# A change to a kernel

A Trainium2 kernel in Tile for eight cores. Each change is traced through the code before it is run; then its result is given, and at the end why.

## The inputs

From the reference program:

~~~python
kernel_name = 'mk_xattn_ffn_d1_seqx_r4_d457e2'
~~~

The reference program's inputs, by name, type and shape, before any split over the cores:

~~~text
x: bfloat16 [4, 512, 512]
ctx_1024: bfloat16 [4, 512, 256]
L0_xattn_Wq: bfloat16 [128, 256]
L0_xattn_bq: bfloat16 [128]
L0_xattn_Wk: bfloat16 [128, 256]
L0_xattn_bk: bfloat16 [128]
L0_ffn_gate_w: bfloat16 [8, 512]
L0_ffn_w_gate: bfloat16 [8, 512, 352]
L0_ffn_w_up: bfloat16 [8, 512, 352]
L0_ffn_w_down: bfloat16 [8, 352, 512]
L0_ffn_sw_gate: bfloat16 [512, 1408]
L0_ffn_sw_up: bfloat16 [512, 1408]
L0_ffn_sw_down: bfloat16 [1408, 512]
L0_ffn_shared_gate_w: bfloat16 [512, 1]
~~~

## The kernel

This version passes the check below.

~~~python
import concourse.bass as bass
import concourse.tile as tile
from concourse import mybir
from concourse.masks import make_identity, make_upper_triangular
from concourse.libnrt import PhysicalAddress
from concourse.replica_groups import get_dma_mask_from_physical, logical_to_physical_core_id
BF = mybir.dt.bfloat16
F32 = mybir.dt.float32
I32 = mybir.dt.int32
ACT = mybir.ActivationFunctionType
ALU = mybir.AluOpType
AX = mybir.AxisListType
ET = mybir.EngineType
CAP = 52
def input_shard_spec():
    ab = ("core_a", "core_b")
    return {
        "x": (ab, "hbm", None),
        "ctx_1024": (ab, None, None),
    }
def kernel(tc, ins, outs):
    nc = tc.nc
    E, I, H, IS, L = 8, 352, 512, 1408, 256
    C = CAP
    x, ctx = ins["x"], ins["ctx_1024"]
    out = outs[0]
    ICH = [(0, 128), (128, 128), (256, 96)]
    with (
        tc.sbuf_pool(name="const", bufs=1) as cp,
        tc.sbuf_pool(name="wts", bufs=1) as wp,
        tc.sbuf_pool(name="work", bufs=2) as kp,
        tc.psum_pool(name="ps", bufs=2) as ps,
        tc.psum_pool(name="psb", bufs=4) as psb,
        tc.psum_pool(name="pso", bufs=1) as pso,
    ):
        ctx_sb = cp.tile([128, 4, 256], BF, name="ctx_sb")
        wqk = cp.tile([128, 2, 256], BF, name="wqk")
        x_sb = cp.tile([128, 2, H], BF, name="x_sb")
        bqk = cp.tile([128, 2], BF, name="bqk")
        gw_sb = cp.tile([9, H], BF, name="gw_sb")
        swg = wp.tile([128, 4, IS], BF, name="swg")
        swu = wp.tile([128, 4, IS], BF, name="swu")
        swd = wp.tile([128, 11, H], BF, name="swd")
        wg = wp.tile([128, E, 4, I], BF, name="wg")
        wu = wp.tile([128, E, 4, I], BF, name="wu")
        wd = wp.tile([128, E, 3, H], BF, name="wd")
        ident = cp.tile([128, 128], BF, name="ident")
        tri = cp.tile([128, 128], BF, name="tri")
        iota = cp.tile([128, E, 64], BF, name="iota")
        ones = cp.tile([128, 1], BF, name="ones")
        bqk_f = cp.tile([128, 2], F32, name="bqk_f")
        nhalf = cp.tile([128, 2], F32, name="nhalf")
        phalf = cp.tile([128, 2], F32, name="phalf")
        scr = cp.tile([128, 1], F32, name="scr")
        wz = cp.tile([128, 128], BF, name="wz")
        ctxT = cp.tile([128, 2, 512], BF, name="ctxT")
        wT = cp.tile([128, 4, 128], BF, name="wT")
        kT = cp.tile([128, 512], BF, name="kT")
        qT = cp.tile([128, 512], BF, name="qT")
        xT = [cp.tile([128, 4, 128], BF, name=f"xT{t}") for t in range(2)]
        dgx = [[cp.tile([128, 128], BF, name=f"dgx{t}{i}") for i in range(2)] for t in range(2)]
        aT = [cp.tile([128, 4, 128], BF, name=f"aT{j}") for j in range(4)]
        x2 = [cp.tile([128, H], F32, name=f"x2_{t}") for t in range(2)]
        x2n = [cp.tile([128, H], BF, name=f"x2n{t}") for t in range(2)]
        x2T = cp.tile([128, 4, L], BF, name="x2T")
        gwT = cp.tile([128, 4, 9], BF, name="gwT")
        selh = [cp.tile([128, 9], BF, name=f"selh{t}") for t in range(2)]
        comb = [cp.tile([128, 9, 1], F32, name=f"comb{t}") for t in range(2)]
        cov = [cp.tile([128, E], BF, name=f"cov{t}") for t in range(2)]
        flag = cp.tile([1, 1 + E], I32, name="flag")
        P = [cp.tile([128, E, 64], BF, name=f"P{t}") for t in range(2)]
        Pw = [cp.tile([128, 4, 2, 64], BF, name=f"Pw{t}") for t in range(2)]
        PT = [cp.tile([128, 4, 128], BF, name=f"PT{t}") for t in range(2)]
        xg = [cp.tile([128, E * 2 * C], BF, name=f"xg{k}") for k in range(4)]
        hT = cp.tile([128, E, 3, 2, 64], BF, name="hT")
        Y = [[cp.tile([128, H], BF, name=f"Y{t}_{q}") for q in range(4)] for t in range(2)]
        hs = [cp.tile([128, L], BF, name=f"hs{c}") for c in range(11)]
        u = [cp.tile([128, H], F32, name=f"u{t}") for t in range(2)]
        pieces = [(0, 0, 256), (0, 256, H), (1, 0, 256), (1, 256, H)]
        y = [cp.tile([128, c1 - c0], BF, name=f"y{i}") for i, (t, c0, c1) in enumerate(pieces)]
        recv = [cp.tile([128, 7, c1 - c0], BF, name=f"recv{i}") for i, (t, c0, c1) in enumerate(pieces)]
        def tps(srcs, rows=128, pool=None, name="p_b"):
            if pool is None:
                pt = ps.tile([128, len(srcs), 128], BF, name="pt", tag="tp")
            else:
                pt = pool.tile([128, len(srcs), 128], BF, name=name)
            for i, s in enumerate(srcs):
                nc.tensor.transpose(pt[:, i, :rows], s, ident[:rows, :rows])
            return pt[:, :, :rows]
        def warm(n, pool):
            w = ps.tile([128, 128], F32, name="pt", tag="tp") if pool is ps else pool.tile([128, 128], F32, name="acc0")
            for _ in range(n):
                nc.tensor.matmul(w[:], wz[:], wz[:], start=True, stop=True)
        with tc.manual_schedule(engines={ET.PE, ET.DVE, ET.Activation, ET.Pool, ET.SP}):
            nc.sync.dma_start(out=ctx_sb[:], in_=ctx[0].rearrange("(j p) c -> p j c", p=128))
            nc.sync.dma_start(out=wqk[:, 0, :], in_=ins["L0_xattn_Wq"][:, :])
            nc.sync.dma_start(out=wqk[:, 1, :], in_=ins["L0_xattn_Wk"][:, :])
            nc.sync.dma_start(out=x_sb[:], in_=x[0].rearrange("(t p) h -> p t h", p=128))
            nc.sync.dma_start(out=bqk[:, 0:1], in_=ins["L0_xattn_bq"].rearrange("(p o) -> p o", o=1))
            nc.sync.dma_start(out=bqk[:, 1:2], in_=ins["L0_xattn_bk"].rearrange("(p o) -> p o", o=1))
            nc.sync.dma_start(out=gw_sb[0:8, :], in_=ins["L0_ffn_gate_w"][:, :])
            nc.sync.dma_start(out=gw_sb[8:9, :], in_=ins["L0_ffn_shared_gate_w"].rearrange("h o -> o h"))
            sg_v = ins["L0_ffn_sw_gate"].rearrange("(k p) i -> p k i", p=128)
            su_v = ins["L0_ffn_sw_up"].rearrange("(k p) i -> p k i", p=128)
            for c0, c1 in ((0, 640), (640, IS)):
                nc.sync.dma_start(out=swg[:, :, c0:c1], in_=sg_v[:, :, c0:c1])
                nc.sync.dma_start(out=swu[:, :, c0:c1], in_=su_v[:, :, c0:c1])
            for e in range(E):
                nc.sync.dma_start(out=wg[:, e], in_=ins["L0_ffn_w_gate"][e].rearrange("(k p) i -> p k i", p=128))
                nc.sync.dma_start(out=wu[:, e], in_=ins["L0_ffn_w_up"][e].rearrange("(k p) i -> p k i", p=128))
                nc.sync.dma_start(out=wd[:, e, 0:2, :], in_=ins["L0_ffn_w_down"][e, 0:256].rearrange("(k p) h -> p k h", p=128))
                nc.sync.dma_start(out=wd[0:96, e, 2, :], in_=ins["L0_ffn_w_down"][e, 256:352])
            nc.sync.dma_start(out=swd[:], in_=ins["L0_ffn_sw_down"].rearrange("(k p) h -> p k h", p=128))
            nc.vector.memset(wz[:], 0.0)
            make_identity(nc, ident[:])
            nc.gpsimd.memset(nhalf[:], -0.5)
            nc.vector.memset(phalf[:], 0.5)
            nc.vector.memset(scr[:], 0.0)
            nc.vector.memset(ones[:], 1.0)
            for t in range(2):
                nc.vector.memset(selh[t][:, 8:9], 0.5)
            nc.scalar.activation(scr[:], scr[:], ACT.Exp)
            make_upper_triangular(nc, tri[:], val=2.0, diag=False)
            nc.gpsimd.iota(iota[:], pattern=[[0, E], [1, 64]], base=-256, channel_multiplier=0,
                           allow_small_or_imprecise_dtypes=True)
            nc.gpsimd.memset(iota[:, :, C:64], 1024.0)
            nc.gpsimd.memset(hT[:], 0.0)
            warm(22, pso)
            def ctx_t(h):
                return tps([ctx_sb[:, j, c * 128:(c + 1) * 128] for c in range(2) for j in (2 * h, 2 * h + 1)])
            def ctx_out(h, copy, p):
                copy(ctxT[:, :, h * 256:h * 256 + 256].rearrange("p c (j q) -> p c j q", j=2), p.rearrange("p (c j) q -> p c j q", c=2))
            def w_t(w):
                p = tps([wqk[:, w, c * 128:(c + 1) * 128] for c in range(2)], pool=psb)
                nc.vector.tensor_copy(wT[:, 2 * w:2 * w + 2, :], p)
            ctx_out(0, nc.scalar.copy, ctx_t(0))
            w_t(1)
            ctx_out(1, nc.vector.tensor_copy, ctx_t(1))
            w_t(0)
            sm = kp.tile([128, 2], F32, name="sm")
            sqo = kp.tile([128, 512], BF, name="sqo")
            nc.scalar.activation(sqo[:], x_sb[:, 0, :], ACT.Identity, accum_out=sm[:, 0:1])
            nc.scalar.activation(sqo[:], x_sb[:, 0, :], ACT.Square, accum_out=sm[:, 1:2])
            nc.vector.tensor_copy(bqk_f[:], bqk[:])
            pk = psb.tile([128, 512], F32, name="p_b")
            pq0 = psb.tile([128, 512], F32, name="p_b")
            pq = psb.tile([128, 512], F32, name="p_b")
            for h in range(2):
                hsl = slice(h * 256, h * 256 + 256)
                for c in range(2):
                    nc.tensor.matmul(pk[:, hsl], wT[:, 2 + c, :], ctxT[:, c, hsl], start=(c == 0), stop=(c == 1))
            for p, lo, hi in ((pq0, 0, 128), (pq, 128, 512)):
                for c in range(2):
                    nc.tensor.matmul(p[:, lo:hi], wT[:, c, :], ctxT[:, c, lo:hi], start=(c == 0), stop=(c == 1))
            nc.scalar.activation(kT[:], pk[:], ACT.Identity, bias=bqk_f[:, 1:2])
            mv1 = [kp.tile([128, 2], F32, name=f"mva{t}") for t in range(2)]
            ve1 = kp.tile([128, 2], F32, name="ve1")
            sd1 = kp.tile([128, 2], F32, name="sd1")
            rs1 = kp.tile([128, 2], F32, name="rs1")
            sdh = kp.tile([128, 2], BF, name="sdh")
            sdl = kp.tile([128, 2], F32, name="sdl")
            nm1 = kp.tile([128, 2], F32, name="nm1")
            sta = kp.tile([128, 6], F32, name="sta")
            nc.vector.tensor_scalar_mul(nm1[:, 0:1], sm[:, 0:1], -1.0 / H)
            nc.vector.tensor_scalar_mul(mv1[0][:, 0:1], sm[:, 0:1], 1.0 / H)
            nc.vector.tensor_scalar(mv1[0][:, 1:2], sm[:, 1:2], 1.0 / H, 1e-5, ALU.mult, ALU.add)
            nc.vector.tensor_scalar_add(qT[:, 0:128], pq0[:, 0:128], bqk_f[:, 0:1])
            nc.vector.scalar_tensor_tensor(ve1[:, 0:1], mv1[0][:, 0:1], nm1[:, 0:1], mv1[0][:, 1:2], ALU.mult, ALU.add)
            nc.vector.bn_stats(sta[:], x_sb[:, 1, :])
            def std1(t):
                ts = slice(t, t + 1)
                nc.gpsimd.tensor_tensor(sd1[:, ts], ve1[:, ts], phalf[:, 0:1], ALU.pow)
                nc.gpsimd.tensor_copy(sdh[:, ts], sd1[:, ts])
                nc.gpsimd.tensor_sub(sdl[:, ts], sd1[:, ts], sdh[:, ts])
                nc.gpsimd.tensor_scalar_mul(dgx[t][0][:], ident[:], sd1[:, ts])
                nc.gpsimd.tensor_scalar_mul(dgx[t][1][:], ident[:], sdl[:, ts])
            std1(0)
            pxT = [tps([x_sb[:, t, k * 128:(k + 1) * 128] for k in range(4)], pool=(None, pso)[t], name="acc1") for t in range(2)]
            nc.scalar.activation(qT[:, 128:512], pq[:, 128:512], ACT.Identity, bias=bqk_f[:, 0:1])
            nc.scalar.copy(xT[0][:], pxT[0])
            sc = []
            for j in range(4):
                p = psb.tile([128, 512], F32, name="p_b")
                nc.tensor.matmul(p[:], qT[:, j * 128:(j + 1) * 128], kT[:], start=True, stop=True)
                sc.append(p)
            pg = tps([gw_sb[:, k * 128:(k + 1) * 128] for k in range(4)], rows=9)
            ex = [kp.tile([128, 512], BF, name=f"ex{j}") for j in range(4)]
            zs = [kp.tile([128, 1], F32, name=f"z{j}") for j in range(4)]
            dgs = [kp.tile([128, 128], BF, name=f"dg{j}") for j in range(4)]
            nms = [kp.tile([128, 1], F32, name=f"nm{j}") for j in range(4)]
            def rowmax(j):
                nc.vector.reduce_max(nms[j][:], sc[j][:], axis=AX.X, negate=True)
                nc.scalar.activation(ex[j][:], sc[j][:], ACT.Exp, bias=nms[j][:], accum_out=zs[j][:])
            rz = [kp.tile([128, 1], F32, name=f"rz{j}") for j in range(4)]
            def recip(j):
                nc.vector.reciprocal(rz[j][:], zs[j][:])
            def diag(j):
                nc.vector.tensor_scalar_mul(dgs[j][:], ident[:], rz[j][:])
            pa = [None] * 4
            def a_t(j):
                if j == 3:
                    pa[3] = [pa3a, pa3b]
                    ph = pa[3]
                else:
                    pa[j] = ps.tile([128, 4, 128], F32, name="pt", tag="tp") if j else pa0
                    ph = [pa[j][:, 0:2, :], pa[j][:, 2:4, :]]
                for k in range(4):
                    nc.tensor.matmul(ph[k // 2][:, k % 2, :], ex[j][:, k * 128:(k + 1) * 128], dgs[j][:], start=True, stop=True)
            pa0 = psb.tile([128, 4, 128], F32, name="p_b")
            pa3a = psb.tile([128, 2, 128], F32, name="p_b")
            at01 = psb.tile([128, 2, 128], F32, name="p_b")
            pa3b = psb.tile([128, 2, 128], F32, name="p_b")
            at = [[None, None], [None, None]]
            def fl(t, h):
                return at[t][h][:].rearrange("p j q -> p (j q)")
            def at_x(t, h, pool):
                at[t][h] = at01 if (t, h) == (0, 1) else pool.tile([128, 2, 128], F32, name=f"acc{t}" if pool is pso else "p_b")
                for i in range(2):
                    nc.tensor.matmul(fl(t, h), dgx[t][i][:], x_sb[:, t, h * 256:h * 256 + 256], start=(i == 0), stop=False)
            def attn(j, t):
                for k in range(4):
                    nc.tensor.matmul(at[t][j // 2][:, j % 2, :], xT[t][:, k, :], aT[j][:, k, :], start=False, stop=(j % 2 == 1 and k == 3))
            sts = [kp.tile([128, 2, 6], F32, name=f"stb{t}") for t in range(2)]
            mvb = kp.tile([128, 2, 2], F32, name="mvb")
            ve5 = kp.tile([128, 2], F32, name="ve5")
            veb = kp.tile([128, 2], F32, name="veb")
            rsb = kp.tile([128, 2], F32, name="rsb")
            nmr = kp.tile([128, 2], F32, name="nmr")
            def x2_stats(t, h):
                nc.vector.bn_stats(sts[t][:, h, :], fl(t, h))
            def x2_copy(t, h):
                nc.scalar.activation(x2[t][:, h * 256:h * 256 + 256], fl(t, h), ACT.Identity,
                                     bias=nm1[:, t:t + 1], scale=rs1[:, t:t + 1])
            def x2_rstd(t):
                nc.vector.bn_aggr(mvb[:, t, :], sts[t][:])
                nc.gpsimd.tensor_tensor(veb[:, t:t + 1], mvb[:, t, 1:2], ve5[:, t:t + 1], ALU.add)
                nc.gpsimd.tensor_tensor(rsb[:, t:t + 1], veb[:, t:t + 1], nhalf[:, 0:1], ALU.pow)
            rowmax(0)
            nc.vector.bn_aggr(mv1[1][:], sta[:])
            rowmax(1)
            nc.vector.tensor_scalar_add(ve1[:, 1:2], mv1[1][:, 1:2], 1e-5)
            rowmax(2)
            std1(1)
            nc.gpsimd.tensor_tensor(rs1[:], ve1[:], nhalf[:], ALU.pow)
            rowmax(3)
            recip(0)
            recip(1)
            at_x(0, 0, pso)
            at_x(0, 1, psb)
            nc.vector.tensor_copy(gwT[:], pg)
            diag(0)
            a_t(0)
            diag(1)
            a_t(1)
            recip(2)
            diag(2)
            a_t(2)
            recip(3)
            nc.scalar.copy(aT[0][:], pa[0][:])
            diag(3)
            a_t(3)
            attn(0, 0)
            nc.vector.tensor_copy(aT[1][:], pa[1][:])
            nc.scalar.copy(aT[2][:], pa[2][:])
            nc.vector.tensor_copy(aT[3][:, 2:4, :], pa[3][1][:])
            nc.scalar.copy(aT[3][:, 0:2, :], pa[3][0][:])
            nc.scalar.activation(scr[:], scr[:], ACT.Silu)
            nc.vector.tensor_copy(xT[1][:], pxT[1])
            for j in range(1, 4):
                attn(j, 0)
            at_x(1, 0, pso)
            at_x(1, 1, psb)
            for j in range(4):
                attn(j, 1)
            x2c = [kp.tile([128, H], BF, name=f"x2c{t}") for t in range(2)]
            dg2 = [kp.tile([128, 128], BF, name=f"dgr{t}") for t in range(2)]
            def x2_scale(t):
                nc.vector.tensor_scalar_mul(dg2[t][:], ident[:], rsb[:, t:t + 1])
            def x2_neg(t):
                nc.vector.tensor_scalar_mul(nmr[:, t:t + 1], mvb[:, t, 0:1], -1.0)
            def x2_cent(t, h):
                nc.scalar.activation(x2c[t][:, h * 256:h * 256 + 256], fl(t, h), ACT.Identity, bias=nmr[:, t:t + 1])
            x2_stats(0, 0)
            nc.vector.tensor_scalar_mul(ve5[:], ve1[:], 1e-5)
            x2_stats(0, 1)
            x2_rstd(0)
            x2_neg(0)
            for t in range(2):
                nc.vector.scalar_tensor_tensor(nm1[:, t:t + 1], mv1[t][:, 0:1], -1.0, rs1[:, t:t + 1], ALU.mult, ALU.mult)
            x2_cent(0, 0)
            x2_cent(0, 1)
            x2_copy(0, 1)
            x2_stats(1, 0)
            x2_scale(0)
            x2_stats(1, 1)
            x2_rstd(1)
            x2_neg(1)
            warm(4, ps)
            def gu_sh(c, p, t0, t1):
                for w, W in enumerate((swg, swu)):
                    for k in range(4):
                        nc.tensor.matmul(p[:, w, t0:t1], W[:, k, c * 128:(c + 1) * 128], x2T[:, k, t0:t1],
                                         start=(k == 0), stop=(k == 3))
            def act_sh(c, p):
                s = kp.tile([128, L], BF, name="s_g", bufs=4)
                nc.scalar.activation(s[:], p[:, 0, :], ACT.Silu)
                nc.vector.tensor_mul(hs[c][:], s[:], p[:, 1, :])
            thp, m8s = [], []
            def router_a(t):
                p = ps.tile([128, 9], F32, name="pt", tag="tp")
                for k in range(4):
                    nc.tensor.matmul(p[:], x2T[:, k, t * 128:(t + 1) * 128], gwT[:, k, :], start=(k == 0), stop=(k == 3))
                m8 = kp.tile([128, 8], F32, name=f"m8{t}")
                nc.vector.max(m8[:], p[:, 0:8])
                nc.vector.tensor_scalar(selh[t][:, 0:8], p[:, 0:8], m8[:, 1:2], 0.5, ALU.is_ge, ALU.mult)
                nb = kp.tile([128, 1], F32, name=f"nb{t}")
                nc.vector.tensor_scalar(nb[:], m8[:, 0:1], m8[:, 1:2], -0.5, ALU.add, ALU.mult)
                th = kp.tile([128, 9], F32, name=f"th{t}")
                nc.scalar.activation(th[:, 0:8], p[:, 0:8], ACT.Tanh, bias=nb[:])
                nc.scalar.activation(th[:, 8:9], p[:, 8:9], ACT.Tanh, scale=0.5)
                thp.append(th)
            def router_b(t):
                pos = ps.tile([128, E], F32, name="pt", tag="tp")
                nc.tensor.matmul(pos[:], tri[:], selh[t][:, 0:8], start=True, stop=True)
                pm = kp.tile([128, E, 1], BF, name=f"pm{t}")
                nc.vector.scalar_tensor_tensor(pm[:, :, 0], selh[t][:, 0:8], -512.0, pos[:], ALU.mult, ALU.add)
                nc.vector.tensor_tensor(P[t][:], iota[:], pm[:].broadcast_to([128, E, 64]), ALU.is_equal)
                nc.vector.scalar_tensor_tensor(comb[t][:, :, 0], thp[t][:], 1.0, selh[t][:], ALU.add, ALU.mult)
                nc.vector.scalar_tensor_tensor(cov[t][:], pos[:], C - 0.5, comb[t][:, 0:8, 0], ALU.is_ge, ALU.mult)
            pc = [psb.tile([128, 2, L], F32, name="p_b") for _ in range(3)]
            def x2_t(t):
                for h in range(2):
                    p = ps.tile([128, 2, 128], F32, name="pt", tag="tp")
                    for k in range(2):
                        nc.tensor.matmul(p[:, k, :], x2c[t][:, (2 * h + k) * 128:(2 * h + k + 1) * 128], dg2[t][:], start=True, stop=True)
                    (nc.scalar.copy if h else nc.vector.tensor_copy)(x2T[:, 2 * h:2 * h + 2, t * 128:(t + 1) * 128], p[:])
            x2_t(0)
            nc.vector.tensor_scalar(x2c[1][:, 0:256], fl(1, 0), mvb[:, 1, 0:1], None, ALU.subtract)
            x2_cent(1, 1)
            x2_copy(1, 1)
            x2_scale(1)
            router_a(0)
            gu_sh(0, pc[0], 0, 128)
            gu_sh(1, pc[1], 0, 128)
            x2_t(1)
            gu_sh(2, pc[2], 0, 128)
            router_a(1)
            for t in range(2):
                nc.gpsimd.tensor_scalar_mul(x2n[t][:], x2c[t][:], rsb[:, t:t + 1])
            gu_sh(0, pc[0], 128, L)
            act_sh(0, pc[0])
            gu_sh(1, pc[1], 128, L)
            act_sh(1, pc[1])
            router_b(0)
            gu_sh(2, pc[2], 128, L)
            act_sh(2, pc[2])
            def shared_gu(c):
                p = psb.tile([128, 2, L], F32, name="p_b")
                gu_sh(c, p, 0, L)
                act_sh(c, p)
            shared_gu(3)
            router_b(1)
            shared_gu(4)
            for t in range(2):
                pw4 = P[t][:].rearrange("p (q r) s -> p q r s", r=2)
                cb4 = comb[t][:, 0:8, :].rearrange("p (q r) o -> p q r o", r=2)
                for r in range(2):
                    nc.gpsimd.tensor_mul(Pw[t][:, :, r ^ t, :], pw4[:, :, r, :], cb4[:, :, r, :].broadcast_to([128, 4, 64]))
            def gather(t, k):
                p = psb.tile([128, E, C], F32, name="p_b")
                nc.tensor.matmul(p[:], x2n[t][:, k * 128:(k + 1) * 128], P[t][:, :, 0:C], start=True, stop=True)
                xv = xg[k][:].rearrange("p (q r) -> p q r", q=4)
                pv = p[:].rearrange("p (q r) s -> p q r s", r=2)
                if t == 0:
                    nc.scalar.copy(xv[:, :, 0:C], pv[:, :, 0, :])
                    nc.vector.tensor_copy(xv[:, :, 3 * C:4 * C], pv[:, :, 1, :])
                else:
                    (nc.scalar.copy if k % 2 else nc.vector.tensor_copy)(
                        xv[:, :, C:3 * C].rearrange("p q (r s) -> p q r s", r=2), pv)
            for i, c in enumerate(range(5, 11)):
                for j in ((0,), (1, 2), (3,), (4, 5), (6,), (7,))[i]:
                    gather(j // 4, j % 4)
                shared_gu(c)
            x2_copy(0, 0)
            x2_copy(1, 0)
            pf = ps.tile([1, 2, E], F32, name="pt", tag="tp")
            for t in range(2):
                nc.tensor.matmul(pf[:, t, :], ones[:], cov[t][:], start=True, stop=True)
            fm = kp.tile([1, 1 + E], F32, name="fm")
            nc.vector.reduce_max(fm[:, 0:1], pf[:].rearrange("p t e -> p (t e)"), axis=AX.X)
            nc.vector.reduce_max(fm[:, 1:1 + E], pf[:].rearrange("p t e -> p e t"), axis=AX.X)
            nc.vector.tensor_scalar(flag[:], fm[:], 0.0, None, ALU.is_gt)
            def down(e):
                p = ps.tile([128, H], F32, name="pt", tag="tp")
                for i, (o, m) in enumerate(ICH):
                    nc.tensor.matmul(p[:], hT[:m, e, i, :, :].rearrange("p a s -> p (a s)"), wd[:m, e, i, :],
                                     start=(i == 0), stop=(i == 2))
                a = e % 2
                nc.scalar.copy(Y[a][e // 2][0:64, :], p[0:64, :])
                nc.vector.tensor_copy(Y[1 - a][e // 2][64:128, :], p[64:128, :])
            for e in range(E):
                for i, (o, m) in enumerate(ICH):
                    p = psb.tile([128, 2, 2 * C], F32, name="p_b")
                    for w, W in enumerate((wg, wu)):
                        for k in range(4):
                            nc.tensor.matmul(p[:m, w, :], W[:, e, k, o:o + m], xg[k][:, e * 2 * C:(e + 1) * 2 * C],
                                             start=(k == 0), stop=(k == 3))
                    s = kp.tile([128, 2, C], BF, name="s_e", bufs=4)
                    nc.scalar.activation(s[:m], p[:m, 0, :].rearrange("p (a s) -> p a s", a=2), ACT.Silu)
                    nc.vector.tensor_mul(hT[:m, e, i, :, 0:C], s[:m], p[:m, 1, :].rearrange("p (a s) -> p a s", a=2))
                if e == 0:
                    for t in range(2):
                        p = tps([Pw[t][:, q].rearrange("p r s -> p (r s)") for q in range(4)])
                        nc.vector.tensor_copy(PT[t][:], p)
                else:
                    down(e - 1)
            def shared_down(i, lo, hi):
                t, c0, c1 = pieces[i]
                if lo == 0:
                    sh[i] = pso.tile([128, 256], F32, name=f"acc{i % 2}")
                for c in range(lo, hi):
                    nc.tensor.matmul(sh[i][:], hs[c][:, t * 128:(t + 1) * 128], swd[:, c, c0:c1], start=(c == 0), stop=(c == 10))
            sh = [None] * 4
            shared_down(0, 0, 3)
            down(E - 1)
            shared_down(0, 3, 11)
        fv = nc.values_load(flag[0:1, 0:1], min_val=0, max_val=1)
        with tc.If(fv != 0, preferred_fallthrough_block=False):
            with tc.For_i(0, E, 1) as e:
                fe = nc.values_load(flag[0:1, bass.ds(e + 1, 1)], min_val=0, max_val=1)
                with tc.If(fe != 0):
                    es = bass.ds(e, 1)
                    p = ps.tile([128, L], F32, name="pt", tag="tp")
                    for t in range(2):
                        nc.tensor.matmul(p[:, t * 128:(t + 1) * 128], cov[t][:, es].broadcast_to([128, 128]), ident[:],
                                         start=True, stop=True)
                    cb = kp.tile([128, L], BF, name="cb")
                    nc.scalar.copy(cb[:], p[:])
                    acc = [psb.tile([128, 512], F32, name="p_b") for t in range(2)]
                    for i, (o, m) in enumerate(ICH):
                        p = psb.tile([128, 2, L], F32, name="p_b")
                        for w, W in enumerate((wg, wu)):
                            for k in range(4):
                                nc.tensor.matmul(p[:m, w, :], W[:, es, k, o:o + m].rearrange("p a m -> p (a m)"), x2T[:, k, :],
                                                 start=(k == 0), stop=(k == 3))
                        s = kp.tile([128, L], BF, name="s_g", bufs=4)
                        nc.scalar.activation(s[:m], p[:m, 0, :], ACT.Silu)
                        h0 = kp.tile([128, L], BF, name="h0")
                        nc.vector.tensor_mul(h0[:m], s[:m], p[:m, 1, :])
                        h1 = kp.tile([128, L], BF, name="h1")
                        nc.vector.tensor_mul(h1[:m], h0[:m], cb[:m])
                        for t in range(2):
                            nc.tensor.matmul(acc[t][:], h1[:m, t * 128:(t + 1) * 128], wd[:m, es, i, :].rearrange("p a h -> p (a h)"),
                                             start=(i == 0), stop=(i == 2))
                    for t in range(2):
                        nc.vector.tensor_add(x2[t][:], acc[t][:], x2[t][:])
        ov = out.rearrange("b (s t p) h -> t p (b s) h", s=2, t=2)
        with tc.collective(replica_groups=[list(range(8))], shared_outs=[r[:] for r in recv], sems=9) as tcc:
            for i, (t, c0, c1) in enumerate(pieces):
                cs = slice(c0, c1)
                if i > 0:
                    shared_down(i, 0, 11)
                moe = psb.tile([128, c1 - c0], F32, name="p_b")
                for q in range(4):
                    nc.tensor.matmul(moe[:], PT[t][:, q, :], Y[t][q][:, cs], start=(q == 0), stop=(q == 3))
                nc.vector.scalar_tensor_tensor(u[t][:, cs], sh[i][:], comb[t][:, 8, :], x2[t][:, cs], ALU.mult, ALU.add)
                nc.vector.tensor_add(y[i][:], moe[:], u[t][:, cs])
                for arm in tc.SwitchCoreId([ET.Pool, ET.SP, ET.Activation], n=128):
                    rank = arm.logical % 8
                    root = logical_to_physical_core_id(arm.logical - rank, arm.node_id_4, trn_type="TRN2")
                    groups = ((1, 3, nc.sync), (3, 7, nc.sync), (7, 8, nc.scalar)) if i == 3 else ((1, 7, nc.sync), (7, 8, nc.scalar))
                    if rank == 0:
                        if i == 0:
                            tcc.wait_entry_barrier(synchronizes=[recv[0][:]])
                        nc.scalar.dma_start(out=ov[t][:, 0, cs], in_=y[i][:])
                        for g, (r0, r1, eng) in enumerate(groups):
                            total = 0
                            for r in range(r0, r1):
                                src = logical_to_physical_core_id(arm.logical + r, arm.node_id_4, trn_type="TRN2")
                                total += bin(get_dma_mask_from_physical(src, root)).count("1")
                            part = recv[i][:, r0 - 1:r1 - 1, :]
                            tcc.wait_inc(tcc.sems[2 * i + g], total, acquire=[part])
                            eng.dma_start(out=ov[t][:, r0:r1, cs], in_=part)
                    else:
                        pa = PhysicalAddress.from_phys(root)
                        tcc.remote_dma(recv[i][:, rank - 1, :], y[i][:], remote_sem=tcc.sems[2 * i + (rank >= 7) + (rank >= 3 and i == 3)], pid=pa.pnc, routing_id=pa.rid,
                                       dma_engine_mask=get_dma_mask_from_physical(arm.pa.phys, root))
~~~

## The check

Each version is built for the chip and then run in the instruction-level simulator with its race detector on. The run must end, and the outputs must be finite and agree with the reference within bounds. A version can fail by a data race, a semaphore race, a deadlock, NaN or inf, wrong values, a read of memory that it has not written, or a refusal by the build. The simulator fills memory that was never written with NaN and refuses most reads of bytes that still belong to an earlier tile. Tile gives a tile its slot at its first write; tiles of one tag take their slots in the order in which the code first writes them, while other ready work may be reordered; a deadlock over slots is found when the kernel is built.

## Change 1, to the kernel above

~~~diff
--- before.py
+++ after.py
@@ -11,7 +11,8 @@
 ALU = mybir.AluOpType
 AX = mybir.AxisListType
 ET = mybir.EngineType
-CAP = 52
+CAP = 56
+CAP2 = 92
 def input_shard_spec():
     ab = ("core_a", "core_b")
     return {
@@ -21,14 +22,14 @@
 def kernel(tc, ins, outs):
     nc = tc.nc
     E, I, H, IS, L = 8, 352, 512, 1408, 256
-    C = CAP
+    W, C2 = CAP, CAP2
     x, ctx = ins["x"], ins["ctx_1024"]
     out = outs[0]
     ICH = [(0, 128), (128, 128), (256, 96)]
     with (
         tc.sbuf_pool(name="const", bufs=1) as cp,
         tc.sbuf_pool(name="wts", bufs=1) as wp,
-        tc.sbuf_pool(name="work", bufs=2) as kp,
+        tc.sbuf_pool(name="work", bufs=1) as kp,
         tc.psum_pool(name="ps", bufs=2) as ps,
         tc.psum_pool(name="psb", bufs=4) as psb,
         tc.psum_pool(name="pso", bufs=1) as pso,
@@ -46,7 +47,8 @@
         wd = wp.tile([128, E, 3, H], BF, name="wd")
         ident = cp.tile([128, 128], BF, name="ident")
         tri = cp.tile([128, 128], BF, name="tri")
-        iota = cp.tile([128, E, 64], BF, name="iota")
+        iota = [cp.tile([128, E, 64], BF, name=f"iota{t}") for t in range(2)]
+        two = cp.tile([128, 128], BF, name="two")
         ones = cp.tile([128, 1], BF, name="ones")
         bqk_f = cp.tile([128, 2], F32, name="bqk_f")
         nhalf = cp.tile([128, 2], F32, name="nhalf")
@@ -71,7 +73,7 @@
         P = [cp.tile([128, E, 64], BF, name=f"P{t}") for t in range(2)]
         Pw = [cp.tile([128, 4, 2, 64], BF, name=f"Pw{t}") for t in range(2)]
         PT = [cp.tile([128, 4, 128], BF, name=f"PT{t}") for t in range(2)]
-        xg = [cp.tile([128, E * 2 * C], BF, name=f"xg{k}") for k in range(4)]
+        xg = [cp.tile([128, E * C2], BF, name=f"xg{k}") for k in range(4)]
         hT = cp.tile([128, E, 3, 2, 64], BF, name="hT")
         Y = [[cp.tile([128, H], BF, name=f"Y{t}_{q}") for q in range(4)] for t in range(2)]
         hs = [cp.tile([128, L], BF, name=f"hs{c}") for c in range(11)]
@@ -117,13 +119,15 @@
             nc.vector.memset(phalf[:], 0.5)
             nc.vector.memset(scr[:], 0.0)
             nc.vector.memset(ones[:], 1.0)
+            nc.vector.memset(two[:], 2.0)
             for t in range(2):
                 nc.vector.memset(selh[t][:, 8:9], 0.5)
             nc.scalar.activation(scr[:], scr[:], ACT.Exp)
             make_upper_triangular(nc, tri[:], val=2.0, diag=False)
-            nc.gpsimd.iota(iota[:], pattern=[[0, E], [1, 64]], base=-256, channel_multiplier=0,
-                           allow_small_or_imprecise_dtypes=True)
-            nc.gpsimd.memset(iota[:, :, C:64], 1024.0)
+            for t in range(2):
+                nc.gpsimd.iota(iota[t][:], pattern=[[0, E], [1 - 2 * t, 64]], base=-256 + t * (W - 1), channel_multiplier=0,
+                               allow_small_or_imprecise_dtypes=True)
+                nc.gpsimd.memset(iota[t][:, :, W:64], 1024.0)
             nc.gpsimd.memset(hT[:], 0.0)
             warm(22, pso)
             def ctx_t(h):
@@ -187,7 +191,7 @@
             ex = [kp.tile([128, 512], BF, name=f"ex{j}") for j in range(4)]
             zs = [kp.tile([128, 1], F32, name=f"z{j}") for j in range(4)]
             dgs = [kp.tile([128, 128], BF, name=f"dg{j}") for j in range(4)]
-            nms = [kp.tile([128, 1], F32, name=f"nm{j}") for j in range(4)]
+            nms = [kp.tile([128, 1], F32, name=f"nmx{j}") for j in range(4)]
             def rowmax(j):
                 nc.vector.reduce_max(nms[j][:], sc[j][:], axis=AX.X, negate=True)
                 nc.scalar.activation(ex[j][:], sc[j][:], ACT.Exp, bias=nms[j][:], accum_out=zs[j][:])
@@ -297,9 +301,9 @@
             x2_neg(1)
             warm(4, ps)
             def gu_sh(c, p, t0, t1):
-                for w, W in enumerate((swg, swu)):
+                for w, M in enumerate((swg, swu)):
                     for k in range(4):
-                        nc.tensor.matmul(p[:, w, t0:t1], W[:, k, c * 128:(c + 1) * 128], x2T[:, k, t0:t1],
+                        nc.tensor.matmul(p[:, w, t0:t1], M[:, k, c * 128:(c + 1) * 128], x2T[:, k, t0:t1],
                                          start=(k == 0), stop=(k == 3))
             def act_sh(c, p):
                 s = kp.tile([128, L], BF, name="s_g", bufs=4)
@@ -320,13 +324,26 @@
                 nc.scalar.activation(th[:, 8:9], p[:, 8:9], ACT.Tanh, scale=0.5)
                 thp.append(th)
             def router_b(t):
-                pos = ps.tile([128, E], F32, name="pt", tag="tp")
-                nc.tensor.matmul(pos[:], tri[:], selh[t][:, 0:8], start=True, stop=True)
+                pos = ps.tile([128, 2, E], F32, name="pt", tag="tp")
+                nc.tensor.matmul(pos[:, 0, :], tri[:], selh[t][:, 0:8], start=True, stop=True)
+                sel = selh[t][:, 0:8]
+                if t == 1:
+                    nc.tensor.matmul(pos[:, 1, :], tri[:], selh[1][:, 0:8], start=True, stop=False)
+                    nc.tensor.matmul(pos[:, 1, :], two[:], selh[0][:, 0:8], start=False, stop=True)
+                    selk = kp.tile([128, E], BF, name="selk")
+                    nc.vector.scalar_tensor_tensor(selk[:], pos[:, 1, :], C2 - 0.5, sel, ALU.is_lt, ALU.mult)
+                    sel = selk[:]
                 pm = kp.tile([128, E, 1], BF, name=f"pm{t}")
-                nc.vector.scalar_tensor_tensor(pm[:, :, 0], selh[t][:, 0:8], -512.0, pos[:], ALU.mult, ALU.add)
-                nc.vector.tensor_tensor(P[t][:], iota[:], pm[:].broadcast_to([128, E, 64]), ALU.is_equal)
+                nc.vector.scalar_tensor_tensor(pm[:, :, 0], sel, -512.0, pos[:, 0, :], ALU.mult, ALU.add)
+                nc.vector.tensor_tensor(P[t][:], iota[t][:], pm[:].broadcast_to([128, E, 64]), ALU.is_equal)
                 nc.vector.scalar_tensor_tensor(comb[t][:, :, 0], thp[t][:], 1.0, selh[t][:], ALU.add, ALU.mult)
-                nc.vector.scalar_tensor_tensor(cov[t][:], pos[:], C - 0.5, comb[t][:, 0:8, 0], ALU.is_ge, ALU.mult)
+                if t == 1:
+                    late = kp.tile([128, E], F32, name="late")
+                    nc.vector.tensor_scalar(late[:], pos[:, 1, :], C2 - 0.5, None, ALU.is_ge)
+                    nc.vector.scalar_tensor_tensor(late[:], pos[:, 0, :], W - 0.5, late[:], ALU.is_ge, ALU.max)
+                    nc.gpsimd.tensor_mul(cov[1][:], late[:], comb[1][:, 0:8, 0])
+                else:
+                    nc.vector.scalar_tensor_tensor(cov[0][:], pos[:, 0, :], W - 0.5, comb[0][:, 0:8, 0], ALU.is_ge, ALU.mult)
             pc = [psb.tile([128, 2, L], F32, name="p_b") for _ in range(3)]
             def x2_t(t):
                 for h in range(2):
@@ -366,17 +383,15 @@
                 cb4 = comb[t][:, 0:8, :].rearrange("p (q r) o -> p q r o", r=2)
                 for r in range(2):
                     nc.gpsimd.tensor_mul(Pw[t][:, :, r ^ t, :], pw4[:, :, r, :], cb4[:, :, r, :].broadcast_to([128, 4, 64]))
-            def gather(t, k):
-                p = psb.tile([128, E, C], F32, name="p_b")
-                nc.tensor.matmul(p[:], x2n[t][:, k * 128:(k + 1) * 128], P[t][:, :, 0:C], start=True, stop=True)
-                xv = xg[k][:].rearrange("p (q r) -> p q r", q=4)
-                pv = p[:].rearrange("p (q r) s -> p q r s", r=2)
-                if t == 0:
-                    nc.scalar.copy(xv[:, :, 0:C], pv[:, :, 0, :])
-                    nc.vector.tensor_copy(xv[:, :, 3 * C:4 * C], pv[:, :, 1, :])
-                else:
-                    (nc.scalar.copy if k % 2 else nc.vector.tensor_copy)(
-                        xv[:, :, C:3 * C].rearrange("p q (r s) -> p q r s", r=2), pv)
+            def gather(f, k):
+                p = psb.tile([128, 4, C2], F32, name="p_b")
+                fs = slice(4 * f, 4 * f + 4)
+                for t, lo, hi in ((0, 0, W), (1, C2 - W, W), (1, W, C2)):
+                    w0 = t * (C2 - W)
+                    nc.tensor.matmul(p[:, :, lo:hi], x2n[t][:, k * 128:(k + 1) * 128], P[t][:, fs, lo - w0:hi - w0],
+                                     start=(lo != C2 - W), stop=(t == 1))
+                (nc.scalar.copy if k % 2 else nc.vector.tensor_copy)(
+                    xg[k][:, f * 4 * C2:(f + 1) * 4 * C2], p[:].rearrange("p e s -> p (e s)"))
             for i, c in enumerate(range(5, 11)):
                 for j in ((0,), (1, 2), (3,), (4, 5), (6,), (7,))[i]:
                     gather(j // 4, j % 4)
@@ -400,14 +415,16 @@
                 nc.vector.tensor_copy(Y[1 - a][e // 2][64:128, :], p[64:128, :])
             for e in range(E):
                 for i, (o, m) in enumerate(ICH):
-                    p = psb.tile([128, 2, 2 * C], F32, name="p_b")
-                    for w, W in enumerate((wg, wu)):
+                    p = psb.tile([128, 2, C2], F32, name="p_b")
+                    for w, M in enumerate((wg, wu)):
                         for k in range(4):
-                            nc.tensor.matmul(p[:m, w, :], W[:, e, k, o:o + m], xg[k][:, e * 2 * C:(e + 1) * 2 * C],
+                            nc.tensor.matmul(p[:m, w, :], M[:, e, k, o:o + m], xg[k][:, e * C2:(e + 1) * C2],
                                              start=(k == 0), stop=(k == 3))
-                    s = kp.tile([128, 2, C], BF, name="s_e", bufs=4)
-                    nc.scalar.activation(s[:m], p[:m, 0, :].rearrange("p (a s) -> p a s", a=2), ACT.Silu)
-                    nc.vector.tensor_mul(hT[:m, e, i, :, 0:C], s[:m], p[:m, 1, :].rearrange("p (a s) -> p a s", a=2))
+                    s = kp.tile([128, C2], BF, name="s_e", bufs=4)
+                    nc.scalar.activation(s[:m], p[:m, 0, :], ACT.Silu)
+                    for t in range(2):
+                        w0 = t * (C2 - W)
+                        nc.vector.tensor_mul(hT[:m, e, i, t ^ (e % 2), 0:W], s[:m, w0:w0 + W], p[:m, 1, w0:w0 + W])
                 if e == 0:
                     for t in range(2):
                         p = tps([Pw[t][:, q].rearrange("p r s -> p (r s)") for q in range(4)])
@@ -434,20 +451,20 @@
                     for t in range(2):
                         nc.tensor.matmul(p[:, t * 128:(t + 1) * 128], cov[t][:, es].broadcast_to([128, 128]), ident[:],
                                          start=True, stop=True)
-                    cb = kp.tile([128, L], BF, name="cb")
+                    cb = kp.tile([128, L], BF, name="cb", bufs=2)
                     nc.scalar.copy(cb[:], p[:])
                     acc = [psb.tile([128, 512], F32, name="p_b") for t in range(2)]
                     for i, (o, m) in enumerate(ICH):
                         p = psb.tile([128, 2, L], F32, name="p_b")
-                        for w, W in enumerate((wg, wu)):
+                        for w, M in enumerate((wg, wu)):
                             for k in range(4):
-                                nc.tensor.matmul(p[:m, w, :], W[:, es, k, o:o + m].rearrange("p a m -> p (a m)"), x2T[:, k, :],
+                                nc.tensor.matmul(p[:m, w, :], M[:, es, k, o:o + m].rearrange("p a m -> p (a m)"), x2T[:, k, :],
                                                  start=(k == 0), stop=(k == 3))
                         s = kp.tile([128, L], BF, name="s_g", bufs=4)
                         nc.scalar.activation(s[:m], p[:m, 0, :], ACT.Silu)
-                        h0 = kp.tile([128, L], BF, name="h0")
+                        h0 = kp.tile([128, L], BF, name="h0", bufs=2)
                         nc.vector.tensor_mul(h0[:m], s[:m], p[:m, 1, :])
-                        h1 = kp.tile([128, L], BF, name="h1")
+                        h1 = kp.tile([128, L], BF, name="h1", bufs=2)
                         nc.vector.tensor_mul(h1[:m], h0[:m], cb[:m])
                         for t in range(2):
                             nc.tensor.matmul(acc[t][:], h1[:m, t * 128:(t + 1) * 128], wd[:m, es, i, :].rearrange("p a h -> p (a h)"),
~~~

### Trace

1. The hunks in order.
 - Constants: `CAP` 52→56, new `CAP2 = 92`; `C` is replaced by `W, C2`. Pool `work` goes from bufs 2 to 1.
 - `iota` becomes two tiles; `two` is new; `xg[k]` becomes `[128, 736]`.
 - Set-up: a memset of `two`, and two iotas, the second descending.
 - `nm{j}` is renamed `nmx{j}`; the loop variable `W` becomes `M` in three places.
 - `router_b`: `pos` is `[128, 2, E]`, with new `selk` and `late`, and `cov[1]` is written on Pool.
 - `gather`: experts `4f..4f+3` in one bank, three matmuls, one copy.
 - Expert loop: `p` is `[128, 2, 92]`, `s` is `[128, 92]`, and two multiplies go into `hT`.
 - Fallback: `cb`, `h0`, `h1` carry their own bufs=2.

2. Names. Does any `C` survive, or does any loop overwrite `W`? The uses of `C` stood in the iota memset, `xg`, `cov`, `gather` and the expert loop, and all are rewritten. The loops that bound `W` in the kernel's own scope (expert loop, fallback) now bind `M`. `router_b` and `gather` therefore read W=56 and C2=92.

3. Work pool at bufs=1. Does some tag hold two live tiles? The passing code gave `nm1` both to the negated mean and to `nms[1]`. With one slot, `nms[1]` would wait on a tile that `x2_copy` reads much later, which would be a cycle; the rename to `nmx1` separates them. The remaining names: `sm sqo mva0/1 ve1 sd1 rs1 sdh sdl nm1 sta ex0-3 z0-3 dg0-3 nmx0-3 rz0-3 stb0/1 mvb ve5 veb rsb nmr x2c0/1 dgr0/1 m80/1 nb0/1 th0/1 pm0/1 selk late fm` are each allocated once. `s_g`, `s_e` (4) and `h0`, `h1` (2) are the repeated tags and state their own bufs, as does `cb` (2). No new slot wait arises.

4. Space. `iota` adds 1024 B, `two` 256 B, and `xg` falls from 4·1664 to 4·1472 B. Halving the single-use work tiles returns about 4 KiB for `ex` alone. The total shrinks.

5. Slot codes. `tri` and `two` hold 2.0 and `selh` holds 0.5, so each earlier selected token counts 1. For t=0, `iota[0]` at s is -256+s for s<56. For t=1 the base is -256+55=-201 with step -1, so s=0 gives -201 and s=55 gives -256. Columns 56..63 become 1024 in both. A selected token has `pm` = -256+pos, exact in bf16 up to magnitude 256; an unselected one has `pm` = pos ≥ 0, which matches nothing. Values near -264 are inexact, but the memset replaces them. Iota, then memset, both write one tile on Pool, an overlap Tile tracks.

6. `router_b(1)`. Can the second group's start damage the first? `pos[:, 0, :]` is complete before `pos[:, 1, :]` starts. The Trainium skill's PSUM page says a first matmul clears bits over the bank and not data, so the 8 finished columns remain. The second group then adds `two`·`selh[0]` with start=False onto its own columns, whose bits are set: the result is n0+pos. At t=0 the unused half is neither written nor read.

7. Operands there. `selk` reads PSUM plus `selh`; `pm` reads `sel` plus PSUM; `late` reads PSUM alone, then PSUM plus itself at equal addresses. Each has one PSUM input, which that page allows on VectorE. The Pool multiply for `cov[1]` has `late`, `comb[1]` and `cov[1]`, all SBUF, so Pool's lack of a PSUM port is not touched. Pool waits on DVE there, and DVE needs nothing later from Pool to finish `late` and `comb`.

8. Overlapping windows. Can two tokens share a column? A tile-0 token sits at column pos, pos<56. A tile-1 token at slot 55-pos sits at 36+55-pos = 91-pos. It is kept only if n0+pos < 91.5, that is 91-pos ≥ n0, past every tile-0 token. With n0=50: pos 41 lands at column 50, pos 42 is dropped by `selk`. With n0=60, tile 0 keeps 56 and tile 1 starts at 60 or above. No collision.

9. Is each dropped token recovered? Tile 0: pos ≥ 55.5 enters `cov[0]`. Tile 1: `late` is 1 for global ≥ 91.5 or local ≥ 55.5, exactly the complement of a match in `P[1]`. `comb` is 0 where unselected. The fallback therefore adds precisely those.

10. `gather(f, k)`. `p` takes 4·92·4 = 1472 B, inside a bank. Trip one: columns 0:56, `P[0]` 0:56, start=True, N=224. Trip two: columns 36:56, w0=36, `P[1]` 0:20, start=False, N=80, stop=True. Trip three: columns 56:92, `P[1]` 20:56, start=True, N=144. Trip two adds onto columns whose bits trip one set; trip three clears bits but keeps data, and nothing accumulates afterwards.

11. Columns 0:36 see no matmul with stop. Does that matter? The PSUM page says the last flag has no observable effect on hardware, so the value stands there. Matmuls also finish in program order, and the copy depends on all three. The whole 368 columns are written before the copy reads them.

12. Copy targets: f=0 writes `xg` 0:368, f=1 writes 368:736; expert e reads e·92 to (e+1)·92, at e=7 644:736. All written by j=7, before the expert loop. The first gather needs `P[1]` and `x2n[1]`; both producers are queued before it, and they wait on nothing behind it. Four `p_b` slots rotate through gathers and shared chunks, each released by ACT or DVE work queued in the same order.

13. Expert to output. e=0: t=0 writes half 0 from columns 0:56, t=1 half 1 from 36:92. e=1: t=0 writes half 1, t=1 half 0. `Pw` uses `r ^ t`, and `down` sends `p[0:64]` to `Y[e % 2]`: at e=1 half 0 is tile 1's. They agree. Columns 36:56 enter both halves, so could a foreign token leak? `Pw[t]` is `P[t]`·`comb`, zero at any slot without a token of tile t. Slots 56..63 keep the zero memset of `hT`.

14. The collective, its semaphores and the remote writes are untouched. The riskiest new access is the overlapping accumulate into columns 36:56, closed by start=False on the second matmul together with the `selk` cut. No step found a race, an unwritten read, a slot cycle or an illegal operand. The forecast is that the version passes.

Verdict before the run: it passes the check (chance of passing: 88 in 100).

### Result

The version passed the check.

## Why change 1 passed

A near version deadlocked:

~~~text
concourse.bass_interp.DeadlockException: Deadlock detected!
Tile nm1_388 (needed by I-409, InstTensorReduce from kernel.py::196) is waiting for a slot of tag 'nm1' (without tag= or offset=, a tile's tag is its name) of pool 'work' (bufs=1); all of that tag's slots are held by nm1_337.
If the tiles on a line above must be live at the same time, raise bufs= for their tag or give some of them another tag.
Core 0, ins I-410, InstActivation from kernel.py::197 deadlocked waiting for instruction I-409, InstTensorReduce from kernel.py::196 to complete in instruction I-410
[cut]
~~~

From that version to this one:

~~~diff
--- before.py
+++ after.py
@@ -192,5 +192,5 @@
             zs = [kp.tile([128, 1], F32, name=f"z{j}") for j in range(4)]
             dgs = [kp.tile([128, 128], BF, name=f"dg{j}") for j in range(4)]
-            nms = [kp.tile([128, 1], F32, name=f"nm{j}") for j in range(4)]
+            nms = [kp.tile([128, 1], F32, name=f"nmx{j}") for j in range(4)]
             def rowmax(j):
                 nc.vector.reduce_max(nms[j][:], sc[j][:], axis=AX.X, negate=True)
@@ -425,5 +425,5 @@
                     for t in range(2):
                         w0 = t * (C2 - W)
-                        nc.vector.tensor_mul(hT[:m, e, i, t, 0:W], s[:m, w0:w0 + W], p[:m, 1, w0:w0 + W])
+                        nc.vector.tensor_mul(hT[:m, e, i, t ^ (e % 2), 0:W], s[:m, w0:w0 + W], p[:m, 1, w0:w0 + W])
                 if e == 0:
                     for t in range(2):
~~~

The riskiest place is the pool edit `tc.sbuf_pool(name="work", bufs=1)`. An untagged tile's tag is its name. `nm1` first holds the negated mean and is later rewritten as that value times `rs1`, which `x2_copy` takes as its bias, and in the earlier kernel `name=f"nm{j}"` gave `nms[1]` the same tag. Two slots protected the pair there.

With one slot, the near version stopped: the message has `nm1_388`, needed by InstTensorReduce I-409, waiting while `nm1_337` holds the only slot. That reduce is `rowmax(1)`. The cycle follows from the code: the first tile is released only after the late `x2_copy` calls, which depend on the attention sums, hence on `ex[1]`, whose Exp needs `nms[1]`. I-410, the Activation waiting for I-409, is likely that Exp. `name=f"nmx{j}"` ends the sharing. The rule, one slot per tag at bufs=1, is stated by the message.

The near diff also turns `hT[:m, e, i, t, 0:W]` into `t ^ (e % 2)`. By the code, `down` sends rows 0:64 to `Y[a]` with `a = e % 2`, so an odd expert needs tile 1 in half 0; plain `t` would swap the halves. The deadlock came first, so no run shows that effect (not run).

The trace in hindsight. Step 3 decided it: it named the shared `nm1` tag, the late read by `x2_copy`, and the rename that separates the two tiles; the near version's message shows the shared tag and the wait for its one slot. Step 13 derived the other differing line: at e=1, tile 0 goes to half 1 and tile 1 to half 0, matching `down`. The result settles for the build that no slot cycle remains with the pool at one buffer, and for the simulator that the half order gives right values. It says nothing about a chip.

To carry over. When a pool's default bufs drops to 1, list every tile name in it that does not state its own bufs, expanding f-strings, and check that no two tiles that must be live at once share a name.
